# A change to a kernel

A Trainium2 kernel in raw Bass. Each change is traced through the code before it is run; then its result is given, and at the end why.

## The inputs

The reference program's inputs, by name, type and shape:

~~~text
x: float32 [50000, 128]
src: int32 [25000]
dst: int32 [25000]
edge_attr_64: float32 [25000, 64]
edge_weight: float32 [25000]
L0_gnn_W1: float32 [128, 128]
L0_gnn_b1: float32 [128]
L0_gnn_W2: float32 [128, 128]
L0_gnn_b2: float32 [128]
L1_gnn_Wqk: float32 [128, 128]
L1_gnn_bqk: float32 [128]
L1_gnn_Wv: float32 [128, 128]
L1_gnn_bv: float32 [128]
L1_gnn_Wo: float32 [128, 128]
L1_gnn_bo: float32 [128]
L1_gnn_gamma: float32 [128]
L1_gnn_beta: float32 [128]
L2_gnn_We1: float32 [320, 32]
L2_gnn_be1: float32 [32]
L2_gnn_We2: float32 [32, 128]
L2_gnn_be2: float32 [128]
L2_gnn_Wn1: float32 [256, 64]
L2_gnn_bn1: float32 [64]
L2_gnn_Wn2: float32 [64, 128]
L2_gnn_bn2: float32 [128]
L3_gnn_W: float32 [128, 128]
L3_gnn_b: float32 [128]
L3_gnn_gamma: float32 [128]
L3_gnn_beta: float32 [128]
~~~

## The kernel

This version passes the check below. Parts that the changes do not touch are left out, as marked.

~~~python
import math
from contextlib import ExitStack, contextmanager
import concourse.bass as bass
from concourse import mybir
F32 = mybir.dt.float32
BF16 = mybir.dt.bfloat16
F16 = mybir.dt.float16
I32 = mybir.dt.int32
ALU = mybir.AluOpType
ACT = mybir.ActivationFunctionType
AX_X = mybir.AxisListType.X
P = 128
D = 128
# ... lines 14 to 16 left out
G = 4
NT = 200
EP = NT * P
NGE = NT // G
LOW_STEP = 2 * G * P
NHI, LO_BITS, NLO = 98, 9, 512
NN = NHI * NLO
# ... lines 24 to 26 left out
NGN = NN // (P * G)
HW = D + 8
XW = D + HW
COPY = 4096
TW = 132
RW = 260
# ... lines 33 to 46 left out
Z_COLS = Z_VALID + NGE
def pipeline(eng, n, parts, slots=2):
    parts = [(p + (0,))[:3] for p in parts]
    deep = max(lag for _, lag, _ in parts)
    looped = (n - deep) // slots * slots
    def step(k):
        for part, lag, more in parts:
            if 0 <= k - lag < n + more:
                part(k - lag, (k - lag) % slots)
    for k in range(deep):
        step(k)
    with eng.Fori(0, looped - slots + 1, slots) as i:
        for k in range(deep, deep + slots):
            for part, lag, _ in parts:
                part(i + (k - lag), (k - lag) % slots)
    for k in range(deep + looped, max(n + lag + more for _, lag, more in parts)):
        step(k)
# ... lines 64 to 89 left out
def build(nc, t, debug):
    root = ExitStack()
    with root:
        def dram(name, shape):
            return nc.dram_tensor(name, shape, F32, kind="ExternalOutput" if debug else "Internal").ap()
        meta_d = dram("meta_d", (NN, 8))
        sum1_d = dram("sum1_d", (NN + G * P, D))
        x1_d = dram("x1_d", (NX, D))
        n_d = dram("n_d", (NN, XW))
        sum_d = dram("sum_d", (NGE * P, G * P))
        src_d = dram("src_d", (EP,))
# ... lines 101 to 107 stand in the diff
        def sb(name, shape, dt=F32, ctx=root):
            return ctx.enter_context(nc.sbuf_tensor(f"{name}_{stage[0]}", shape, dt))
        def sem(name):
            return nc.alloc_semaphore(f"{name}_{stage[0]}")
        @contextmanager
        def phase():
# ... lines 114 to 128 left out
        table_src = sb("table_src", [P, NT], I32)
# ... lines 130 to 144 left out
        urow = sb("urow", [1, 2 * TW])
# ... lines 146 to 151 left out
        passed = {n: sem("passed_" + n) for n in ("pool", "dve", "act", "pe", "sp")}
        def hold(name, eng, s, value):
            eng.wait_ge(s, value)
            eng.sem_inc(passed[name], 1)
        def rows_of(table, g, width, first=0):
            return table[bass.ds(g * (G * P) + first, G * P), 0:width].rearrange("(j p) f -> p j f", p=P)
# ... lines 158 to 165 left out
        def summing_parts(dve, st, tmp, root, rs, nb, link, mixed, rooted, inverted, scaled):
# ... lines 167 to 197 left out
        def gather(pool, out, table, index, s):
            pool.indirect_dma_start(out=out, out_offset=None, in_=table,
                                    in_offset=bass.IndirectOffsetOnAxis(ap=index, axis=0)).then_inc(s, 16)
# ... lines 201 to 204 left out
        with phase() as c:
# ... lines 206 to 215 left out
            before = sb("before", [NT // 2, 2], I32, c)
# ... lines 217 to 234 left out
            neg, root, rs, nb = (sb(n, [P, 2, G], F32, c) for n in ("neg", "root", "rs", "nb"))
# ... lines 236 to 254 left out
            loads, zeroed, zero_ready, vec, columns_ps, columns_in, weights_ps, act_link, rows_out, x_copied, \
                hot_ready, lows_ready, hot_used, deg_ready, root_ready, totals_ready, offsets_ps, meta_ready, meta_out, \
                groups_ready, cols_ready, cols_ps, set_up, firsts_ready = (sem(n) for n in (
# ... lines 258 to 260 left out
            ms_in = [sem(f"ms_in{s}") for s in range(2)]
            q = [{n: sem(f"c{conv}_{n}") for n in (
# ... lines 263 to 266 left out
            er_in, bc_in, sums_out, sums_back, bcd_in, bcs_in = (
                [[sem(f"c{conv}_{n}{s}") for s in range(2)] for conv in range(2)]
# ... lines 269 to 294 left out
            with nc.Block() as block:
                @block.sync
                def _(sp):
# ... lines 298 to 306 left out
                    for s in range(2):
                        for conv in range(2):
                            sp.sem_inc(sums_out[conv][s], 16)
                    sp.wait_ge(rows_out, 48)
                    def stages(conv):
                        e = q[conv]
                        def load_bc(g, s):
# ... lines 314 to 338 left out
                    sp.wait_ge(zeroed, 16 * (NN // (P * 28) + 1))
# ... lines 340 to 342 left out
                def _(pool):
# ... lines 344 to 350 left out
                    def stages(conv):
# ... lines 352 to 363 left out
                        if conv == 0:
                            pool.wait_ge(zeroed, 16 * (NN // (P * 28) + 1))
                        else:
                            pool.wait_ge(x_copied, 16 * (NX // COPY))
                        def scatter(g, s):
# ... lines 369 to 378 left out
                            pool.sem_inc(e["landed"], 1)
                        pool.sem_inc(e["landed"], 2)
# ... lines 381 to 384 left out
                def _(pe):
# ... lines 386 to 407 left out
                    pe.sem_inc(hot_used, 2)
                    pe.wait_ge(set_up, 1)
# ... lines 410 to 421 left out
                    def stages(conv):
                        e = q[conv]
                        pe.sem_inc(e["sums_ps"], 2)
                        pe.sem_inc(e["he_ps"], 2)
                        pe.sem_inc(e["comb_ps"], 2)
# ... lines 427 to 480 left out
                def _(act):
# ... lines 482 to 495 left out
                    act.dma_start(sum1_d[NN:NN + G * P, :].rearrange("(p r) f -> p (r f)", p=P), zero_rows[:, 0:G * D]).then_inc(
# ... lines 497 to 502 left out
                    act.wait_ge(set_up, 1)
                    def signs(g, s):
                        hold("act", act, hot_used, g + 1)
                        for j in range(G):
                            last = nc.scalar.activation(lows[:, s, 0, j, :], iota[:, :], ACT.Sign,
                                                        bias=split["ls"][:, bass.ds(g * G + j, 1)])
                        last.then_inc(lows_ready, 1)
                    def stages(conv):
                        e = q[conv]
                        act.sem_inc(e["h_ready"], 2)
                        act.sem_inc(e["sums_in"], 2)
                        act.sem_inc(e["he_ready"], 1)
                        act.sem_inc(e["add_ready"], 2)
# ... lines 516 to 563 left out
                def _(dve):
# ... lines 565 to 578 left out
                    nc.vector.tensor_scalar(edge_cols[:, 0, 64:64 + NGE], dstF[:, G:NT + 1:G], last_row, None, ALU.mult).then_inc(
# ... lines 580 to 590 left out
                    dve.sem_inc(groups_ready, 1)
# ... lines 592 to 609 left out
                    dve.sem_inc(set_up, 1)
# ... lines 611 to 624 left out
                    dve.sem_inc(firsts_ready, 1)
# ... lines 626 to 692 left out
                    def stages(conv):
                        e = q[conv]
                        dve.sem_inc(e["mask_ready"], 2)
                        dve.sem_inc(e["reach_ready"], 2)
                        dve.sem_inc(e["combine_ready"], 2)
# ... lines 698 to 712 left out
                        def scales(g, s):
# ... lines 714 to 716 left out
                            nc.vector.tensor_tensor(nb[:, s, :], neg[:, s, :], rs[:, s, :], ALU.mult).then_inc(e["scaled"], 1)
# ... lines 718 to 755 left out
                        if conv == 0:
# ... lines 757 to 759 left out
                            dve.sem_inc(cols_ready, 1)
                            finalize()
                            dve.wait_ge(zeroed, 16 * (NN // (P * 28) + 1))
# ... lines 763 to 765 left out
                        def reached(g, s):
# ... lines 767 to 776 left out
                            if conv == 0:
# ... lines 778 to 784 left out
                                dve.sem_inc(e["combine_ready"], 1)
# ... lines 786 to 817 left out
        with phase() as c:
# ... lines 819 to 824 left out
            root, rs, nb = (sb(n, [P, S8, G], F32, c) for n in ("root", "rs", "nb"))
# ... lines 826 to 829 left out
            sum_link, mixed, rooted, inverted, scaled, summed, set_up, set_link, of_ready, x1_ps, h_ready, tail_ready, row_ready = (sem(f"nd_{n}") for n in (
                    "sum_link", "mixed", "rooted", "inverted", "scaled", "summed", "set_up", "set_link", "of_ready", "x1_ps",
                    "h_ready", "tail_ready", "row_ready"))
            rows_in, stored = ([sem(f"nd_{n}{s}") for s in range(S8)] for n in ("rows_in", "stored"))
            with nc.Block() as block:
                @block.sync
                def _(sp):
                    for s in range(S8):
                        sp.sem_inc(stored[s], 16)
                    def load(g, s):
                        sp.wait_ge(stored[s], (g - s) * 2 + 16)
                        sp.dma_start(T[:, s, :, HW:XW], node_rows_of(x1_d, g, D)).then_inc(rows_in[s], 16)
                        sp.dma_start(mt[:, s, :, :], node_rows_of(meta_d, g, 8)).then_inc(rows_in[s], 16)
                    def store(g, s):
                        hold("sp", sp, row_ready, g + S8 + 1)
                        sp.wait_ge(tail_ready, g + 1)
                        sp.dma_start(node_rows_of(n_d, g, XW), T[:, s, :, :]).then_inc(stored[s], 16)
                    pipeline(sp, NGN, [(load, 0), (store, 5)], S8)
                    for s in range(S8):
                        sp.wait_ge(stored[s], 16 * ((NGN - s + S8 - 1) // S8) + 16)
                @block.vector
                def _(dve):
# ... lines 852 to 855 left out
                    nc.vector.scalar_tensor_tensor(out=last_bias[:, :], in0=he_last[1][:, :], scalar=not_bias[:, :],
                                                   in1=only_bias[:, :], op0=ALU.mult, op1=ALU.add).then_inc(set_up, 1)
                    dve.sem_inc(row_ready, S8)
# ... lines 859 to 869 left out
                    differences, squares, total, inverse, weighting, offset = summing_parts(
                        dve, st, tmp, root, rs, nb, sum_link, mixed, rooted, inverted, scaled)
                    pipeline(dve, NGN, [(stats, 0), (inverse, 1), (rows_summed, 0), (differences, 0), (offset, 1), (squares, 0),
                                        (total, 0), (biased, 2)], S8)
                @block.scalar
                def _(act):
                    act.preload_act_table(ACT.Sqrt)
                    act.wait_ge(set_up, 1)
                    def of(g, s):
                        hold("act", act, row_ready, g + 1)
# ... lines 880 to 884 left out
                    def relus(g, s):
                        act.wait_ge(scaled, g + 1)
                        for j in range(G):
                            last = nc.scalar.activation(T[:, s, j, 0:D], bank[s][:, j * P:(j + 1) * P], ACT.Relu,
                                                        bias=nb[:, s, j:j + 1], scale=rs[:, s, j:j + 1])
                        last.then_inc(h_ready, 1)
                    roots = rooting(act, tmp, root, mixed, rooted)
                    pipeline(act, NGN, [(of, 0), (relus, 2), (roots, 1), (tails, 1)], S8)
                @block.tensor
                def _(pe):
# ... lines 895 to 901 left out
                                                    of_group[0:NGN + 1, s, :], start=False, stop=True, skip_group_check=True)
                        last.then_inc(x1_ps, 1)
                    pipeline(pe, NGN, [(x1, 0)], S8)
        with phase() as c:
            S8 = 8
            xs = sb("xs", [P, S8, G, XW], F32, c)
# ... lines 908 to 913 stand in the diff
            st = sb("st", [P, S8, B + G, 6], F32, c)
            tmp = sb("tmp", [P, 2, 3, B + G], F32, c)
            root, rs, nb = (sb(n, [P, S8, B + G], F32, c) for n in ("root", "rs", "nb"))
            sum_link, mixed, rooted, inverted = (sem(f"at_{n}") for n in ("sum_link", "mixed", "rooted", "inverted"))
            hdT, attT = (sb(n, [P, 2, G * P], F32, c) for n in ("hdT", "attT"))
            junk = sb("junk", [P, G, D + 1], F32, c)
            score, e, rden = (sb(n, [P, S8, G], F32, c) for n in ("score", "e", "rden"))
            same = sb("same", [P, 4, G, P], F32, c)
            sums = sb("sums", [P, 4, G, TW], F32, c)
            summed2, scaled, indexed, weighted, hdT_ps, hdT_in, r_ps, clip_link, score_ready, \
                e_ready, same_ready, sum_ps, sum_in, set_up, attT_ps, attT_in, o_ps, o_used, rden_ready, row_link, z_ready, \
                x2_link, x2_ready = (sem(f"at_{n}") for n in (
                    "summed2", "scaled", "indexed", "weighted", "hdT_ps", "hdT_in", "r_ps",
                    "clip_link", "score_ready", "e_ready", "same_ready", "sum_ps", "sum_in", "set_up", "attT_ps",
                    "attT_in", "o_ps", "o_used", "rden_ready", "row_link", "z_ready", "x2_link", "x2_ready"))
            rows_in = [sem(f"at_rows_in{s}") for s in range(S8)]
            first_in = [sem(f"at_first_in{s}") for s in range(4)]
            nb_link, n_summed, nz_ready, nx_link, nx_ready = (sem(f"at_{n}") for n in (
                "nb_link", "n_summed", "nz_ready", "nx_link", "nx_ready"))
            n_in, n_stored = ([sem(f"at_{n}{s}") for s in range(4)] for n in ("n_in", "n_stored"))
            bc_in, stored = ([sem(f"at_{n}{s}") for s in range(4)] for n in ("bc_in", "stored"))
            hdT_p, rp, sum_p, attT_p, o_p = bank[0], [bank[1], bank[2]], bank[3], bank[4], [bank[5], bank[6]]
            def count8(g, s, dmas):
                return (g - s) * (2 * dmas) + 16 * dmas
            def count4(g, s):
                return (g - s % 4) * 4 + 16
            def chunk_of(table, g, width):
                return table[bass.ds(g * (B * P), B * P), 0:width].rearrange("(p j) f -> p j f", p=P)
            with nc.Block() as block:
                @block.gpsimd
                def _(pool):
                    pool.wait_ge(set_up, 1)
                    def src_used(g, s):
                        hold("pool", pool, sum_in, g * G + G + 1)
                    def dst_used(g, s):
                        hold("pool", pool, x2_ready, g + 1)
                    def rows(g, s):
                        for j in range(G):
                            edges = g * G + j
                            gather(pool, xs[:, s, j, :], n_d, srcI[:, edges:edges + 1], rows_in[s])
                            gather(pool, xd[:, s, j, :], n_d, dstI[:, edges:edges + 1], rows_in[s])
                    def exps(g, s):
                        hold("pool", pool, score_ready, g + 2)
                        nc.gpsimd.tensor_tensor(e[:, s, :], base[:, :], score[:, s, :], ALU.pow).then_inc(e_ready, 1)
                    unrolled(NGE, [(exps, 3), (src_used, S8), (dst_used, S8), (rows, 0)], S8)
                @block.sync
                def _(sp):
                    def bc_used(g, s):
                        sp.wait_ge(same_ready, g + 1)
                    def load_bc(g, s):
                        sp.dma_start(bc[:, s % 4, :], dst_d[bass.ds(g * (G * P), G * P)].partition_broadcast(P)).then_inc(
                            bc_in[s % 4], 16)
                    def first_used(g, s):
# ... lines 967 to 972 stand in the diff
                    def load_nodes(g, s):
                        sp.wait_ge(n_stored[s % 4], count4(g, s))
                        sp.dma_start(nt[:, s % 4, :, :], chunk_of(n_d, g, XW)).then_inc(n_in[s % 4], 16)
# ... lines 976 to 989 stand in the diff
                    dve.sem_inc(score_ready, 1)
                    dve.sem_inc(o_used, 2)
                    for s in range(4):
                        dve.sem_inc(stored[s], 16)
                        dve.sem_inc(n_stored[s], 16)
                    def indices(g, s):
                        dve.wait_ge(rows_in[s], count8(g, s, 2 * G))
                        nc.vector.tensor_copy(table_src[:, bass.ds(g * G, G)], xs[:, s, :, D + M_INDEX])
                        nc.vector.tensor_copy(table_dst[:, bass.ds(g * G, G)], xd[:, s, :, D + M_INDEX])
                        nc.vector.tensor_copy(ginv_dst[:, bass.ds(g * G, G)], xd[:, s, :, D + M_GINV])
                        nc.vector.tensor_copy(w_src[:, bass.ds(g * G, G)], xs[:, s, :, D + M_GINV])
                    def scores(g, s):
                        dve.wait_ge(r_ps, g + 1)
                        for j in range(G):
                            last = nc.vector.scalar_tensor_tensor(
                                out=junk[:, j, :], in0=rp[j // 2][:, (j % 2) * TW:(j % 2) * TW + D + 1], scalar=float(D) ** -0.5,
                                in1=xs[:, s, j, 0:D + 1], op0=ALU.mult, op1=ALU.mult, accum_out=score[:, s, j:j + 1])
# ... lines 1007 to 1009 left out
                    def sames(g, s):
                        dve.wait_ge(bc_in[s % 4], count4(g, s))
                        equal_rows(same[:, s % 4, :, :], bc[:, s % 4, :], g).then_inc(same_ready, 1)
# ... lines 1013 to 1035 left out
                    def added(g, s):
                        dve.wait_ge(stored[s % 4], count4(g, s))
# ... lines 1038 to 1041 left out
                    differences, squares, total, inverse, weighting, offset = summing_parts(
                        dve, st, tmp, root, rs, nb, sum_link, mixed, rooted, inverted, scaled)
                    def nodes_biased(g, s):
                        dve.wait_ge(n_in[s % 4], count4(g, s))
# ... lines 1046 to 1062 left out
                    pipeline(dve, NGE, [(nodes_biased, 1, -1), (denominator, 6), (inverse, 2, late), (attended, 6), (offset, 2, late),
# ... lines 1064 to 1068 left out
                def _(act):
                    act.preload_act_table(ACT.Sqrt)
                    act.wait_ge(set_up, 1)
# ... lines 1072 to 1080 left out
                    def total(j):
                        def part(g, s):
                            act.wait_ge(sum_ps, g * G + j + 1)
                            nc.scalar.activation(sums[:, s % 4, j, 0:D + 1], sum_p[:, 0:D + 1], ACT.Copy).then_inc(sum_in, 1)
# ... lines 1085 to 1088 left out
                    def normed(g, s):
                        act.wait_ge(scaled, g + late + 1)
                        at = (s + late) % S8
                        for j in range(G):
                            last = nc.scalar.activation(hd[:, s, j, :], hd[:, s, j, :], ACT.Identity,
                                                        bias=nb[:, at, B + j:B + j + 1],
# ... lines 1095 to 1097 left out
                    def nodes_normed(half):
                        def part(g, s):
                            act.wait_ge(scaled, g + 1)
                            for j in range(half * G, half * G + G):
                                last = nc.scalar.activation(nt[:, s % 4, j, 0:D], nt[:, s % 4, j, 0:D], ACT.Identity,
                                                            bias=nb[:, s, j:j + 1], scale=rs[:, s, j:j + 1])
# ... lines 1104 to 1109 left out
                def _(pe):
                    pe.wait_ge(set_up, 1)
# ... lines 1112 to 1124 left out
                    def total(j):
                        def part(g, s):
                            if j == 0:
                                pe.wait_ge(same_ready, g + 1)
                                pe.wait_ge(first_in[s % 4], count4(g, s))
# ... lines 1130 to 1148 left out
                    pipeline(pe, NGE, [(total(0), 4), (product, 2), (total(1), 4), (attended, 5), (total(2), 4),
                                       (transposes, 1), (total(3), 4), (output, 5)], S8)
        with phase() as c:
# ... lines 1152 to 1155 left out
            xs, hs, sums = (sb(n, [P, 4, G, D], F32, c) for n in ("xs", "hs", "sums"))
# ... lines 1157 to 1161 left out
            root, rs, nb = (sb(n, [P, S8, norms], F32, c) for n in ("root", "rs", "nb"))
            sum_link, mixed, rooted, inverted = (sem(f"mlp_{n}") for n in ("sum_link", "mixed", "rooted", "inverted"))
# ... lines 1164 to 1168 left out
            same = sb("same", [P, 2, G, P], F32, c)
            x3 = sb("x3", [P, 4, G, D], F32, c)
            nx = sb("nx", [P, 4, B, D], F32, c)
            nv = sb("nv", [P, 4, B, TW], F32, c)
            nm = sb("nm", [P, 4, B, 8], F32, c)
            nd_ready = sem("mlp_nd_ready")
            n_summed, n_summed3, nh_ready, nx_ready, tails_ready, nv_ready = (sem(f"mlp_{n}") for n in (
                "n_summed", "n_summed3", "nh_ready", "nx_ready", "tails_ready", "nv_ready"))
            n_in, nx_stored, nv_stored = ([sem(f"mlp_{n}{s}") for s in range(4)] for n in ("n_in", "nx_stored", "nv_stored"))
            summed, scaled, h_ready, hT_ps, hsT_in, hdT_in, hid_ps, hid_in, msg_ps, msg_in, \
                nhid_ps, nhid_in, nmsg_ps, nmsg_in, same_ready, sum_ps, sum_in, set_up, r_link, x3_ready = (
                    sem(f"mlp_{n}") for n in (
                        "summed", "scaled", "h_ready", "hT_ps", "hsT_in", "hdT_in",
                        "hid_ps", "hid_in", "msg_ps", "msg_in", "nhid_ps", "nhid_in", "nmsg_ps", "nmsg_in", "same_ready",
                        "sum_ps", "sum_in", "set_up", "r_link", "x3_ready"))
            tail_link, weighted = sem("mlp_tail_link"), sem("mlp_weighted")
            rows_in = [sem(f"mlp_rows_in{s}") for s in range(S8)]
            ef_in, bc_in, stored = ([sem(f"mlp_{n}{s}") for s in range(4)] for n in ("ef_in", "bc_in", "stored"))
            first_in = [sem(f"mlp_first_in{s}") for s in range(4)]
            hs_p, hd_p, hid_p, msg_p, nhid_p, nmsg_p, sum_p = bank[0], bank[1], bank[2], bank[3], bank[4], bank[5], bank[6]
            def count4(g, s, dmas=1):
                return (g - s % 4) * (4 * dmas) + 16 * dmas
            def chunk_of(table, g, first, width):
                return table[bass.ds(g * (B * P), B * P), first:first + width].rearrange("(p j) f -> p j f", p=P)
            def count8(g, s, dmas):
                return (g - s) * (2 * dmas) + 16 * dmas
            with nc.Block() as block:
                @block.gpsimd
                def _(pool):
                    pool.wait_ge(set_up, 1)
                    def src_used(g, s):
                        hold("pool", pool, h_ready, g + 1)
                    def dst_used(g, s):
                        hold("pool", pool, x3_ready, g + 1)
                    def rows(g, s):
                        for j in range(G):
                            edges = g * G + j
                            gather(pool, xs[:, s % 4, j, :], x2_d, table_src[:, edges:edges + 1], rows_in[s])
                            gather(pool, xd[:, s, j, :], x2_d, table_dst[:, edges:edges + 1], rows_in[s])
                    unrolled(NGE, [(src_used, 4), (dst_used, S8), (rows, 0)], S8)
                @block.sync
                def _(sp):
# ... lines 1211 to 1214 left out
                    def bc_used(g, s):
                        sp.wait_ge(same_ready, g + 1)
                    def load_bc(g, s):
                        sp.dma_start(bc[:, s % 4, :], dst_d[bass.ds(g * (G * P), G * P)].partition_broadcast(P)).then_inc(
                            bc_in[s % 4], 16)
                    def first_used(g, s):
                        hold("sp", sp, sum_in, g * G + G + 1)
                    def load_first(g, s):
# ... lines 1223 to 1237 stand in the diff
                        sp.dma_start(chunk_of(r_d, g, D, TW), nv[:, s % 4, :, :]).then_inc(nv_stored[s % 4], 16)
                        sp.dma_start(chunk_of(v_d, g, 0, TW), nv[:, s % 4, :, :]).then_inc(nv_stored[s % 4], 16)
                    pipeline(sp, NGE, [(load_nodes, 0, -1), (ef_used, 5), (load_ef, 1), (bc_used, 6), (load_bc, 2), (first_used, 8), (load_first, 4),
# ... lines 1241 to 1247 stand in the diff
                    nc.vector.memset(nhid[64:65, :, :], 1.0)
                    nc.vector.memset(nv[:, :, :, D + 2:TW], 0.0)
                    nc.vector.tensor_copy(own_tail[:, :, 1], seg_end[:, :])
                    nc.vector.tensor_tensor(w_src[:, :], w_src[:, :], ew[:, :], ALU.mult)
                    nc.vector.tensor_tensor(rg_dst[:, :], ginv_dst[:, :], seg_end[:, :], ALU.mult).then_inc(tail_link, 1)
                    dve.wait_ge(tail_link, 1)
                    nc.vector.tensor_tensor(own_tail[:, :, 0], rg_dst[:, :], ginv_dst[:, :], ALU.mult).then_inc(tail_link, 1)
                    dve.wait_ge(tail_link, 2)
                    nc.vector.memset(st[:, :, :, :], 0.0)
                    nc.vector.memset(sums[:, 3, G - 1, :], 0.0).then_inc(sum_in, 1)
                    dve.wait_ge(sum_in, 1)
                    dve.sem_inc(set_up, 1)
# ... lines 1260 to 1266 stand in the diff
                        for j in range(G):
                            nc.vector.bn_stats(st[:, s, j, :], xs[:, s % 4, j, :])
                        for j in range(G):
                            last = nc.vector.bn_stats(st[:, s, G + j, :], xd[:, s, j, :])
                        last.then_inc(summed, 1)
# ... lines 1272 to 1274 left out
                    def sames(g, s):
                        dve.wait_ge(bc_in[s % 4], count4(g, s))
                        equal_rows(same[:, s % 2, :, :], bc[:, s % 4, :], g).then_inc(same_ready, 1)
                    def own(g, s):
                        dve.wait_ge(stored[s % 4], count4(g, s))
                        nc.vector.tensor_tensor(x3[:, s % 4, :, :], xd[:, s, :, :], hd[:, s, :, :], ALU.add).then_inc(r_link, 1)
                    def with_sums(g, s):
                        dve.wait_ge(r_link, g + 1)
                        dve.wait_ge(sum_in, g * G + G + 1)
                        nc.vector.tensor_tensor(x3[:, s % 4, :, :], x3[:, s % 4, :, :], sums[:, s % 4, :, :], ALU.add).then_inc(x3_ready, 1)
                    def nodes_stats(g, s):
                        dve.wait_ge(n_in[s % 4], count4(g, s, 2))
                        for j in range(B):
                            last = nc.vector.bn_stats(st[:, s, 2 * G + j, :], nx[:, s % 4, j, :])
                        last.then_inc(n_summed, 1)
                    def nodes_h2(g, s):
                        dve.wait_ge(scaled, g + 1)
                        dve.wait_ge(nv_stored[s % 4], count4(g, s, 2))
                        for j in range(BD):
                            last = nc.vector.tensor_scalar(nv[:, s % 4, j, 0:D], nx[:, s % 4, j, :], rs[:, s, 2 * G + j:2 * G + j + 1],
                                                           nb[:, s, 2 * G + j:2 * G + j + 1], ALU.mult, ALU.add)
                        last.then_inc(nd_ready, 1)
                    def nodes_added(g, s):
                        dve.wait_ge(nd_ready, g + 1)
                        dve.wait_ge(nh_ready, g + 1)
                        nc.vector.scalar_tensor_tensor(out=nx[:, s % 4, :, :], in0=nv[:, s % 4, :, 0:D], scalar=0.0, in1=nx[:, s % 4, :, :],
                                                       op0=ALU.max, op1=ALU.add).then_inc(nx_ready, 1)
                    def tails(g, s):
                        dve.wait_ge(nv_stored[s % 4], count4(g, s, 2))
                        nc.vector.tensor_copy(nv[:, s % 4, :, D:D + 2], nm[:, s % 4, :, M_Q:M_BARE + 1]).then_inc(tails_ready, 1)
                    def nodes_stats3(g, s):
                        dve.wait_ge(nx_ready, g + 1)
                        for j in range(B):
                            last = nc.vector.bn_stats(st[:, (s + late) % S8, C3 + j, :], nx[:, s % 4, j, :])
# ... lines 1309 to 1315 left out
                    differences, squares, total, inverse, weighting, offset = summing_parts(
                        dve, st, tmp, root, rs, nb, sum_link, mixed, rooted, inverted, scaled)
# ... lines 1318 to 1320 left out
                    pipeline(dve, NGE, [(inverse, 2), (hdT_copy, 4), (weigh, 2 + late, -1), (own, 7), (weighed, 2 + late, -1),
# ... lines 1322 to 1325 left out
                def _(act):
                    act.preload_act_table(ACT.Sqrt)
                    act.wait_ge(set_up, 1)
                    def relus(g, s):
                        act.wait_ge(scaled, g + 1)
                        for k, x, h in ((0, xs[:, s % 4, :, :], hs[:, s % 4, :, :]), (G, xd[:, s, :, :], hd[:, s, :, :])):
                            for j in range(G):
                                last = nc.scalar.activation(h[:, j, :], x[:, j, :], ACT.Relu, bias=nb[:, s, k + j:k + j + 1],
# ... lines 1334 to 1338 left out
                    def hidden(g, s):
                        act.wait_ge(hid_ps, g + 1)
                        nc.scalar.activation(hid[:, s % 2, :], hid_p[0:32, :], ACT.Relu, bias=C["be1"][0:32, :]).then_inc(hid_in, 1)
                    def message(g, s):
                        act.wait_ge(msg_ps, g + 1)
                        nc.scalar.activation(msg[:, s % 2, :], msg_p[:, :], ACT.Relu, bias=C["be2"][:, :]).then_inc(msg_in, 1)
                    def nhidden(g, s):
                        act.wait_ge(nhid_ps, g + 1)
                        nc.scalar.activation(nhid[0:64, s % 2, :], nhid_p[0:64, :], ACT.Relu, bias=C["bn1"][0:64, :]).then_inc(nhid_in, 1)
                    def nmessage(g, s):
                        act.wait_ge(nmsg_ps, g + 1)
                        nc.scalar.activation(nmsg[:, s % 2, :, :].rearrange("p j f -> p (j f)"), nmsg_p[:, :],
                                             ACT.Relu).then_inc(nmsg_in, 1)
                    def total(j):
                        def part(g, s):
                            act.wait_ge(sum_ps, g * G + j + 1)
                            nc.scalar.activation(sums[:, s % 4, j, :], sum_p[:, 0:D], ACT.Copy).then_inc(sum_in, 1)
                        return part
                    def nodes_h2(g, s):
                        act.wait_ge(scaled, g + 1)
                        act.wait_ge(nv_stored[s % 4], count4(g, s, 2))
                        for j in range(BD, B):
                            last = nc.scalar.activation(nv[:, s % 4, j, 0:D], nx[:, s % 4, j, :], ACT.Identity,
                                                        bias=nb[:, s, 2 * G + j:2 * G + j + 1], scale=rs[:, s, 2 * G + j:2 * G + j + 1])
                        last.then_inc(nh_ready, 1)
                    def nodes_v(g, s):
# ... lines 1365 to 1367 left out
                        for j in range(B):
                            last = nc.scalar.activation(nv[:, s % 4, j, 0:D], nx[:, s % 4, j, :], ACT.Relu,
                                                        bias=nb[:, at, C3 + j:C3 + j + 1], scale=rs[:, at, C3 + j:C3 + j + 1])
                        last.then_inc(nv_ready, 1)
                    roots = rooting(act, tmp, root, mixed, rooted)
                    pipeline(act, NGE, [(hsT_copy, 4), (total(0), 6), (nodes_h2, 2, -1), (nhidden, 5), (total(1), 6), (hidden, 4),
# ... lines 1374 to 1376 left out
                def _(pe):
                    pe.wait_ge(set_up, 1)
# ... lines 1379 to 1384 left out
                    def hidden(g, s):
# ... lines 1386 to 1389 left out
                        hold("pe", pe, ef_in[s % 4], count4(g, s))
# ... lines 1391 to 1406 left out
                    def total(j):
                        def part(g, s):
                            if j == 0:
                                pe.wait_ge(same_ready, g + 1)
                                pe.wait_ge(first_in[s % 4], count4(g, s))
                                pe.wait_ge(nmsg_in, g + 1)
                            before = sums[:, s % 4, j - 1, :] if j else sums[:, (s - 1) % 4, G - 1, :]
                            pe.wait_ge(sum_in, g * G + j + 1)
                            nc.tensor.matmul(sum_p[:, 0:D], same[:, s % 2, j, :], nmsg[:, s % 2, j, :], start=True, stop=False)
                            nc.tensor.matmul(sum_p[:, 0:D], carry[:, s % 4, j, :], before, start=False, stop=True).then_inc(sum_ps, 1)
                        return part
                    pipeline(pe, NGE, [(total(0), 6), (nhidden, 5), (total(1), 6), (hidden, 4), (total(2), 6),
# ... lines 1419 to 1426 stand in the diff
            nv_in = [sem(f"gc_nv_in{s}") for s in range(4)]
            st = sb("st", [P, S8, 2 * G, 6], F32, c)
            tmp = sb("tmp", [P, 2, 3, 2 * G], F32, c)
            root, rs, nb = (sb(n, [P, S8, 2 * G], F32, c) for n in ("root", "rs", "nb"))
            bc = sb("bc", [P, 4, G * P], F32, c)
            same = sb("same", [P, 4, G, P], F32, c)
            sums = sb("sums", [P, 4, G, TW], F32, c)
            slot_free, set_up, summed, sum_link, mixed, rooted, inverted, weighted, scaled, tails_ready, h_ready, same_ready, sum_ps, sum_in, \
                v_ready, gram_done, gram_zero = (
                sem(f"gc_{n}") for n in (
                    "slot_free", "set_up", "summed", "sum_link", "mixed", "rooted", "inverted", "weighted", "scaled", "tails_ready",
                    "h_ready", "same_ready", "sum_ps", "sum_in", "v_ready", "gram_done", "gram_zero"))
            src_in, dst_in, scattered = ([sem(f"gc_{n}{s}") for s in range(S8)] for n in ("src_in", "dst_in", "scattered"))
            bc_in = [sem(f"gc_bc_in{s}") for s in range(4)]
            first_in = [sem(f"gc_first_in{s}") for s in range(4)]
            sum_p = bank[4]
            def count8(g, s, dmas):
                return (g - s) * (2 * dmas) + 16 * dmas
            def count4(g, s):
                return (g - s % 4) * 4 + 16
            with nc.Block() as block:
                @block.gpsimd
                def _(pool):
                    pool.wait_ge(set_up, 1)
                    def written(g, s):
                        hold("pool", pool, scattered[s], count8(g, s, G))
                        hold("pool", pool, gram_done, g + 1)
                    def rows(g, s):
# ... lines 1455 to 1461 stand in the diff
                            edges = g * G + j
                            pool.indirect_dma_start(out=r_d, out_offset=bass.IndirectOffsetOnAxis(ap=out_row[:, edges:edges + 1], axis=0),
                                                    in_=rd[:, s, j, :], in_offset=None).then_inc(scattered[s], 16)
                    unrolled(NGE, [(written, S8), (rows, 0), (scatter, 6)], S8)
                @block.sync
# ... lines 1467 to 1473 stand in the diff
                        sp.dma_start(bc[:, s % 4, :], dst_d[bass.ds(g * (G * P), G * P)].partition_broadcast(P)).then_inc(
                            bc_in[s % 4], 16)
                    def first_used(g, s):
                        hold("sp", sp, sum_in, g * G + G + 1)
                    def load_first(g, s):
                        load_carry(sp, g, s).then_inc(first_in[s % 4], 16)
                    def load_nodes(g, s):
                        sp.wait_ge(nodes_done, g + 1)
                        sp.dma_start(nv[:, s % 4, :, :], v_d[bass.ds(g * (B * P), B * P), :].rearrange("(p j) f -> p j f", p=P)).then_inc(
                            nv_in[s % 4], 16)
                    pipeline(sp, NGE, [(bc_used, 4), (load_bc, 0), (first_used, 4), (load_first, 0), (load, 0), (load_nodes, 0, -1)], S8)
# ... lines 1485 to 1491 stand in the diff
                    dve.wait_ge(sum_in, 1)
                    dve.sem_inc(set_up, 1)
                    dve.sem_inc(nodes_done, 4)
                    def stats(g, s):
                        dve.wait_ge(src_in[s], count8(g, s, G))
                        dve.wait_ge(dst_in[s], count8(g, s, 1))
                        for j in range(G):
                            nc.vector.bn_stats(st[:, s, j, :], xs[:, s, j, 0:D])
                        for j in range(G):
                            last = nc.vector.bn_stats(st[:, s, G + j, :], rd[:, s, j, 0:D])
# ... lines 1502 to 1504 left out
                    differences, squares, total, inverse, weighting, offset = summing_parts(
                        dve, st, tmp, root, rs, nb, sum_link, mixed, rooted, inverted, scaled)
# ... lines 1507 to 1509 left out
                    def tails(g, s):
                        nc.vector.tensor_copy(rd[:, s, :, V_SUM:V_COUNT + 1], own_tail[:, bass.ds(g * G, G), :]).then_inc(tails_ready, 1)
                    def sames(g, s):
                        dve.wait_ge(bc_in[s % 4], (g - s % 4) * 4 + 16)
                        for j in range(G):
                            to = bc[:, s % 4, j * P:(j + 1) * P]
                            last = nc.vector.tensor_scalar(same[:, s % 4, j, :], to, dstF[:, bass.ds(g * G + (j + 1), 1)],
                                                           w_src[:, bass.ds(g * G + j, 1)], ALU.is_equal, ALU.mult)
                        last.then_inc(same_ready, 1)
                    def own(g, s):
                        dve.wait_ge(tails_ready, g + 1)
                        dve.wait_ge(sum_in, g * G + G + 1)
                        for j in range(G):
                            last = nc.vector.scalar_tensor_tensor(
                                out=rd[:, s, j, D:2 * D + 1], in0=sums[:, s % 4, j, 0:D + 1], scalar=rg_dst[:, bass.ds(g * G + j, 1)],
                                in1=rd[:, s, j, D:2 * D + 1], op0=ALU.mult, op1=ALU.add)
                        last.then_inc(v_ready, 1)
                    pipeline(dve, NGE, [(inverse, 2), (weigh, 2), (own, 5), (weighed, 2), (offset, 2), (stats, 1), (sames, 2), (rows_summed, 1),
                                        (differences, 1), (tails, 2), (squares, 1), (total, 1)], S8)
                    dve.wait_ge(gram_done, NGE)
# ... lines 1530 to 1532 left out
                def _(act):
                    act.preload_act_table(ACT.Sqrt)
                    act.wait_ge(set_up, 1)
                    def total(j):
                        def part(g, s):
                            act.wait_ge(sum_ps, g * G + j + 1)
                            nc.scalar.activation(sums[:, s % 4, j, 0:D + 1], sum_p[:, 0:D + 1], ACT.Copy).then_inc(sum_in, 1)
                        return part
# ... lines 1541 to 1547 stand in the diff
                                                        scale=rs[:, s, G + j:G + j + 1])
                        last.then_inc(h_ready, 1)
                    roots = rooting(act, tmp, root, mixed, rooted)
                    pipeline(act, NGE, [(total(0), 3), (total(1), 3), (relus, 2), (total(2), 3), (total(3), 3), (roots, 1)], S8)
                @block.tensor
                def _(pe):
# ... lines 1554 to 1557 left out
                                     skip_group_check=True)
                    def total(j):
                        def part(g, s):
                            if j == 0:
                                pe.wait_ge(same_ready, g + 1)
                                pe.wait_ge(h_ready, g + 1)
# ... lines 1564 to 1570 stand in the diff
                    def moments(j):
                        def part(g, s):
                            if j == 0:
                                pe.wait_ge(v_ready, g + 1)
                            v = rd[:, s, j, D:V_COUNT + 1]
                            nc.tensor.matmul(bank[7][:, 0:D + 2], v[:, 0:D], v, start=False, stop=False, skip_group_check=True)
# ... lines 1577 to 1581 left out
                    def node_moments(j):
                        def part(g, s):
                            if j == 0:
                                pe.wait_ge(nv_in[s % 4], count4(g, s))
# ... lines 1586 to 1591 left out
                    pipeline(pe, NGE, [p for j in range(G) for p in ((total(j), 3), (moments(j), 7), (node_moments(j), 2, -1))], S8)
# ... lines 1593 to 1595 left out
        with phase() as c:
# ... lines 1597 to 1599 left out
            rows_ps, rows_ready, y_ps, z_ready, e_ps, link, var_ready, pow_done = (sem(f"bn_{n}") for n in ("rows_ps", "rows_ready", "y_ps", "z_ready", "e_ps", "link", "var_ready", "pow_done"))
# ... lines 1601 to 1644 left out
        with phase() as c:
# ... lines 1646 to 1649 left out
            wT_ps, wT_in, y_ps, y_used, link2, y_ready = (sem(f"out_{n}") for n in (
                "wT_ps", "wT_in", "y_ps", "y_used", "link2", "y_ready"))
            rows_in = [sem(f"out_rows_in{s}") for s in range(S8)]
            stored = [sem(f"out_stored{s}") for s in range(S8)]
            with nc.Block() as block:
                @block.sync
                def _(sp):
                    for s in range(S8):
                        sp.sem_inc(stored[s], 16)
                    def load(g, s):
                        sp.wait_ge(stored[s], (g - s) * 2 + 16)
                        sp.dma_start(r[:, s, :, :], node_rows_of(r_d, g, RW)).then_inc(rows_in[s], 16)
# ... lines 1662 to 1678 left out
                def _(act):
# ... lines 1680 to 1683 left out
                    def store(g, s):
                        act.wait_ge(y_ready, g + 1)
                        act.dma_start(node_rows_of(t["out"], g, D), y[:, s, :, :]).then_inc(stored[s], 16)
                    pipeline(act, NGN, [(to_sbuf, 0), (store, 2)], S8)
                    for s in range(S8):
                        act.wait_ge(stored[s], 16 * ((NGN - s + S8 - 1) // S8) + 16)
                @block.vector
                def _(dve):
                    dve.sem_inc(y_used, 2)
# ... lines 1693 to 1753 left out
~~~

## The check

Each version is built for the chip and then run in the instruction-level simulator with its race detector on. The run must end, and the outputs must be finite and agree with the reference within bounds. A version can fail by a data race, a semaphore race, a deadlock, NaN or inf, wrong values, a read of memory that it has not written, or a refusal by the build. The simulator fills memory that was never written with NaN and refuses most reads of bytes that still belong to an earlier tile.

## Change 1, to the kernel above

~~~diff
--- before.py
+++ after.py
@@ -101,7 +101,6 @@
         dst_d = dram("dst_d", (EP,))
         first_d = dram("first_d", (EP,))
         x2_d = dram("x2_d", (NN + EP, D))
-        x3_d = dram("x3_d", (NN + EP, D))
         v_d = dram("v_d", (NN, TW))
         r_d = dram("r_d", (NN + EP, RW))
         stage = [0]
@@ -908,6 +907,8 @@
             xd = sb("xd", [P, S8, G, XW], F32, c)
             hd = xd[:, :, :, 0:D]
             x2 = sb("x2", [P, 4, G, D], F32, c)
+            clear = sb("clear", [P, G, TW], F32, c)
+            cleared = sem("at_cleared")
             B, late = 2 * G, 5
             nt = sb("nt", [P, 4, B, XW], F32, c)
             bc = sb("bc", [P, 4, G * P], F32, c)
@@ -967,6 +968,10 @@
                         hold("sp", sp, sum_in, g * G + G + 1)
                     def load_first(g, s):
                         load_carry(sp, g, s).then_inc(first_in[s % 4], 16)
+                    sp.wait_ge(set_up, 1)
+                    def clear_v(g, s):
+                        sp.dma_start(r_d[bass.ds(g * (G * P) + NN, G * P), D:RW].rearrange("(j p) f -> p j f", p=P),
+                                     clear[:, :, :]).then_inc(cleared, 16)
                     def store(g, s):
                         sp.wait_ge(x2_ready, g + 1)
                         sp.dma_start(rows_of(x2_d, g, D, NN), x2[:, s % 4, :, :]).then_inc(stored[s % 4], 16)
@@ -976,14 +981,16 @@
                     def store_nodes(g, s):
                         sp.wait_ge(nx_ready, g + 1)
                         sp.dma_start(chunk_of(x2_d, g, D), nt[:, s % 4, :, 0:D]).then_inc(n_stored[s % 4], 16)
-                    pipeline(sp, NGE, [(bc_used, 4), (load_bc, 0), (load_nodes, 0, -1), (first_used, 6), (load_first, 2), (store, 8),
+                    pipeline(sp, NGE, [(bc_used, 4), (load_bc, 0), (load_nodes, 0, -1), (first_used, 6), (load_first, 2), (clear_v, 2), (store, 8),
                                        (store_nodes, 3, -1)], S8)
+                    sp.wait_ge(cleared, 16 * NGE)
                     for s in range(4):
                         sp.wait_ge(n_stored[s], 16 * ((NGE - 1 - s + 3) // 4) + 16)
                         sp.wait_ge(stored[s], 16 * ((NGE - s + 3) // 4) + 16)
                 @block.vector
                 def _(dve):
                     nc.vector.memset(st[:, :, :, :], 0.0)
+                    nc.vector.memset(clear[:, :, :], 0.0)
                     nc.vector.memset(sums[:, 3, G - 1, :], 0.0).then_inc(sum_in, 1)
                     dve.wait_ge(sum_in, 1)
                     dve.sem_inc(set_up, 1)
@@ -1223,15 +1230,14 @@
                         load_carry(sp, g, s).then_inc(first_in[s % 4], 16)
                     def store(g, s):
                         sp.wait_ge(x3_ready, g + 1)
-                        sp.dma_start(rows_of(x3_d, g, D, NN), x3[:, s % 4, :, :]).then_inc(stored[s % 4], 16)
+                        sp.dma_start(rows_of(r_d, g, D, NN), x3[:, s % 4, :, :]).then_inc(stored[s % 4], 16)
                     def load_nodes(g, s):
                         hold("sp", sp, nv_ready, g + 1)
-                        hold("sp", sp, nx_stored[s % 4], count4(g, s, 2))
+                        hold("sp", sp, nx_stored[s % 4], count4(g, s))
                         sp.dma_start(nx[:, s % 4, :, :], chunk_of(x2_d, g, 0, D)).then_inc(n_in[s % 4], 16)
                         sp.dma_start(nm[:, s % 4, :, :], chunk_of(meta_d, g, 0, 8)).then_inc(n_in[s % 4], 16)
                     def store_x3(g, s):
                         sp.wait_ge(nx_ready, g + 1)
-                        sp.dma_start(chunk_of(x3_d, g, 0, D), nx[:, s % 4, :, :]).then_inc(nx_stored[s % 4], 16)
                         sp.dma_start(chunk_of(r_d, g, 0, D), nx[:, s % 4, :, :]).then_inc(nx_stored[s % 4], 16)
                     def store_v(g, s):
                         sp.wait_ge(nv_ready, g + 5)
@@ -1241,7 +1247,7 @@
                                        (store_x3, 3, -1), (store_v, 4, -1), (store, 8)], S8)
                     for s in range(4):
                         sp.wait_ge(stored[s], 16 * ((NGE - s + 3) // 4) + 16)
-                        sp.wait_ge(nx_stored[s], 32 * ((NGE - 1 - s + 3) // 4) + 32)
+                        sp.wait_ge(nx_stored[s], 16 * ((NGE - 1 - s + 3) // 4) + 16)
                         sp.wait_ge(nv_stored[s], 32 * ((NGE - 1 - s + 3) // 4) + 32)
                 @block.vector
                 def _(dve):
@@ -1260,7 +1266,7 @@
                     dve.sem_inc(nv_ready, 4)
                     for s in range(4):
                         dve.sem_inc(stored[s], 16)
-                        dve.sem_inc(nx_stored[s], 32)
+                        dve.sem_inc(nx_stored[s], 16)
                         dve.sem_inc(nv_stored[s], 32)
                     def stats(g, s):
                         dve.wait_ge(rows_in[s], count8(g, s, 2 * G))
@@ -1419,8 +1425,9 @@
                                        (nmessage, 5), (message, 4), (total(3), 6), (transposes, 3)], S8)
         with phase() as c:
             S8 = 8
-            xs = sb("xs", [P, S8, G, TW], F32, c)
+            xs = sb("xs", [P, S8, G, RW], F32, c)
             rd = sb("rd", [P, S8, G, RW], F32, c)
+            h = sb("h", [P, 4, G, TW], F32, c)
             B = 2 * G
             nv = sb("nv", [P, 4, B, TW], F32, c)
             nodes_done = sem("gc_nodes_done")
@@ -1455,7 +1462,7 @@
                         pool.sem_inc(slot_free, 1)
                         for j in range(G):
                             edges = g * G + j
-                            gather(pool, xs[:, s, j, 0:D], x3_d, table_src[:, edges:edges + 1], src_in[s])
+                            gather(pool, xs[:, s, j, :], r_d, table_src[:, edges:edges + 1], src_in[s])
                     def scatter(g, s):
                         hold("pool", pool, v_ready, g + 1)
                         for j in range(G):
@@ -1467,7 +1474,7 @@
                 def _(sp):
                     def load(g, s):
                         sp.wait_ge(slot_free, g + 1)
-                        sp.dma_start(rd[:, s, :, 0:D], rows_of(x3_d, g, D, NN)).then_inc(dst_in[s], 16)
+                        sp.dma_start(rd[:, s, :, 0:D], rows_of(r_d, g, D, NN)).then_inc(dst_in[s], 16)
                     def bc_used(g, s):
                         sp.wait_ge(same_ready, g + 1)
                     def load_bc(g, s):
@@ -1485,7 +1492,7 @@
                 @block.vector
                 def _(dve):
                     nc.vector.memset(bank[7][:, :], 0.0)
-                    nc.vector.memset(xs[:, :, :, D:TW], 1.0)
+                    nc.vector.memset(h[:, :, :, D:TW], 1.0)
                     nc.vector.memset(rd[:, :, :, V_COUNT + 1:RW], 0.0)
                     nc.vector.memset(bank[1][:, :], 0.0).then_inc(gram_zero, 1)
                     nc.vector.memset(sums[:, 3, G - 1, :], 0.0).then_inc(sum_in, 1)
@@ -1541,7 +1548,7 @@
                     def relus(g, s):
                         act.wait_ge(scaled, g + 1)
                         for j in range(G):
-                            nc.scalar.activation(xs[:, s, j, 0:D], xs[:, s, j, 0:D], ACT.Relu, bias=nb[:, s, j:j + 1],
+                            nc.scalar.activation(h[:, s % 4, j, 0:D], xs[:, s, j, 0:D], ACT.Relu, bias=nb[:, s, j:j + 1],
                                                  scale=rs[:, s, j:j + 1])
                         for j in range(G):
                             last = nc.scalar.activation(rd[:, s, j, D:2 * D], rd[:, s, j, 0:D], ACT.Relu, bias=nb[:, s, G + j:G + j + 1],
@@ -1564,7 +1571,7 @@
                                 pe.wait_ge(first_in[s % 4], count4(g, s))
                             before = sums[:, s % 4, j - 1, 0:D + 1] if j else sums[:, (s - 1) % 4, G - 1, 0:D + 1]
                             pe.wait_ge(sum_in, g * G + j + 1)
-                            nc.tensor.matmul(sum_p[:, 0:D + 1], same[:, s % 4, j, :], xs[:, s, j, 0:D + 1], start=True, stop=False)
+                            nc.tensor.matmul(sum_p[:, 0:D + 1], same[:, s % 4, j, :], h[:, s % 4, j, 0:D + 1], start=True, stop=False)
                             nc.tensor.matmul(sum_p[:, 0:D + 1], carry[:, s % 4, j, :], before, start=False,
                                              stop=True).then_inc(sum_ps, 1)
                         return part
~~~

### Trace

1. Hunks in order.
 - `x3_d` is removed.
 - Attention allocates `clear` [128,4,132] and semaphore `cleared`.
 - Its sp block gains `sp.wait_ge(set_up, 1)`, `clear_v` at lag 2, and an end wait on `cleared`.
 - DVE memsets `clear`.
 - MLP: `store` and `store_x3` write only `r_d`; the `nx_stored` counts go from two DMAs to one (hold, end wait, initial credit).
 - Graph phase: `xs` widens from TW to RW; `h` [128,4,4,132] is new.
 - The gather reads whole `r_d` rows, and `load` reads `r_d` columns 0:128.
 - The memset of ones, the relu output and the matmul moving operand shift to `h`.

2. Is every `x3_d` use gone? The printed uses were two MLP stores, the gather and `load`; all are replaced. The marked gaps are unchanged lines and cannot be checked.

3. `clear_v` shapes: destination `r_d[g*512+50176 : +512, 128:260]` rearranged to [128,4,132]; source [128,4,132]. They match. For g=0 the rows are 50176..50687. For g=49 they end at 50176+25600=75776, which is the table's row count NN+EP. The lag of 2 leaves `deep` at 8; looped = 42//8*8 = 40. k=8..47 loops over groups 6..45; the head does 0..5 and the tail 46..49. All 50 groups are covered once.

4. Is `clear` filled before sp reads it? DVE issues the memsets of `st`, `clear`, then `sums` with `.then_inc(sum_in, 1)`, waits `sum_in` 1, then increments `set_up`. The Trainium skill describes VectorE as a strict FIFO in which the next operation starts after the pipe drains, so the last memset's completion covers the one before. sp waits on `set_up`. Could that wait block a cycle? DVE's prelude before `set_up` waits only on its own `sum_in`. It closes there.

5. `cleared`: 50 DMAs add 16 each, 800. The only wait is `16 * NGE` = 800, the full total, so no partial completion can satisfy it. `clear` is never rewritten, so sharing one semaphore costs nothing.

6. MLP `nx_stored`: credit 16. `count4(0,0)`=16, `count4(4,0)`=4*4+16=32, met after the store of group 0. Middle, g=24: 112 = 16+6*16, six stores (0,4,..,20). End, s=0: 16*((49+3)//4)+16 = 16*13+16 = 224; groups 0,4,..,48 are 13 stores, 208+16 = 224. For s=1: 16*12+16 = 208, stores 1..45 are 12. Balanced, and the surviving store is the one that reads `nx` before its slot reloads.

7. Is any byte of a gathered `r_d` row unwritten? Node rows: 0:128 by `store_x3`, 128:260 by `store_v` (`chunk_of(r_d, g, D, TW)`, 128+132=260), 49 groups of 1024 = 50176 = NN. Inside `nv`, columns 0:128 come from relu, 128:130 from `tails`, 130:132 from the memset. Edge rows: 0:128 by MLP `store` over 50 groups, 128:260 by `clear_v`. All bytes are written, and the end waits of both phases drain these stores.

8. Graph-phase gather: `xs[:, s, j, :]` is 260 wide, matching a full row of `r_d`. `stats` uses `xs[..., 0:D]`. Each group posts 4*16 on `src_in[s]`; `count8(8,0,4)` = 8*8+64 = 128, two full groups. Unchanged.

9. `h` has four slots where `xs` had eight. Can relu of g+4 overwrite what PE still reads for g? ACT runs `total(3)` of g at k=g+3 after `sum_ps` >= 4g+4, and relu of g+4 at k=g+6. PE raises `sum_ps` on the carry matmul issued after the one that reads `h`; matmuls complete in program order per the Trainium skill. So slot 0 for g=4 is written at k=6, after `sum_ps` 4 was seen at k=3. Closed. Read side: PE waits `h_ready` g+1. Column 128 is the memset 1.0, ordered by `set_up`; relu writes 0:128 only.

10. Reuse of `xs`: `written(g)` waits `scattered` of g; that scatter waits `v_ready`, which follows `sum_in`, the matmuls, and `h_ready`. Stats precede `scaled`, hence relu. Both readers of `xs` are finished by then.

11. Space. Graph phase: xs 33280, rd 33280, h 8448, nv 16896, st 1536, tmp 192, root/rs/nb 768, bc 8192, same 8192, sums 8448: 119232 bytes. Attention's printed tiles come to about 150.9 kB, `clear` adding 2112. Root tables are partly unseen, but the graph phase stays well under attention.

12. The riskiest point: `r_d` is now read by gathers and by `load` while `scatter` writes it. At k=20 pool gathers group 20 and scatters group 14; the `v_ready` wait between them does not cover that gather, and sharing a queue is not enough to order these two. So do rows coincide? `table_src` holds `M_INDEX`. `x2_d` and `x3_d` had the same NN+EP layout, so the index should name a node row for a node with no edges, else the row of its last edge. Scatter's `out_row` is built on a left-out line. The last phase reads node rows of `r_d`, and `seg_end` marks segment ends, which suggests end edges go to their node's row and other edges to a spare row NN+edge. Under that reading the scatter hits nodes that have edges and non-end edge rows, while the gather hits bare nodes and end-edge rows: disjoint.

13. `load` of g against scatters: scatter of g follows from data loaded by `load` of g; scatters of other groups touch other edge rows or node rows, which `load` never reads. At g=20, rows 60416..60927 meet only scatter 20, ordered after it. The passing kernel already keeps many scatters into `r_d` in flight, so overlap by whole table would have applied among those also, though that does not decide the cross-queue pair.

14. Weighing: counts, shapes, initialisation and the `h` ring all close. The riskiest access is the gather from `r_d` beside the scatter; `bass.IndirectOffsetOnAxis(ap=out_row[...])` separates the rows only if `out_row` is as step 12 infers. A pass is the more likely forecast, with a DRAM data race on `r_d` as the alternative.

Verdict before the run: it passes the check (chance of passing: 66 in 100).

### Result

The version passed the check. It also gave the right result on a Trainium2 chip.

## Why change 1 passed

A near version produced NaN or inf:

~~~text
NonfiniteError: r_d has 6336 nan elements, 19.038461538461537% of the runs that the gather moves
~~~

From that version to this one:

~~~diff
--- before.py
+++ after.py
@@ -908,4 +908,6 @@
             hd = xd[:, :, :, 0:D]
             x2 = sb("x2", [P, 4, G, D], F32, c)
+            clear = sb("clear", [P, G, TW], F32, c)
+            cleared = sem("at_cleared")
             B, late = 2 * G, 5
             nt = sb("nt", [P, 4, B, XW], F32, c)
@@ -967,4 +969,8 @@
                     def load_first(g, s):
                         load_carry(sp, g, s).then_inc(first_in[s % 4], 16)
+                    sp.wait_ge(set_up, 1)
+                    def clear_v(g, s):
+                        sp.dma_start(r_d[bass.ds(g * (G * P) + NN, G * P), D:RW].rearrange("(j p) f -> p j f", p=P),
+                                     clear[:, :, :]).then_inc(cleared, 16)
                     def store(g, s):
                         sp.wait_ge(x2_ready, g + 1)
@@ -976,6 +982,7 @@
                         sp.wait_ge(nx_ready, g + 1)
                         sp.dma_start(chunk_of(x2_d, g, D), nt[:, s % 4, :, 0:D]).then_inc(n_stored[s % 4], 16)
-                    pipeline(sp, NGE, [(bc_used, 4), (load_bc, 0), (load_nodes, 0, -1), (first_used, 6), (load_first, 2), (store, 8),
+                    pipeline(sp, NGE, [(bc_used, 4), (load_bc, 0), (load_nodes, 0, -1), (first_used, 6), (load_first, 2), (clear_v, 2), (store, 8),
                                        (store_nodes, 3, -1)], S8)
+                    sp.wait_ge(cleared, 16 * NGE)
                     for s in range(4):
                         sp.wait_ge(n_stored[s], 16 * ((NGE - 1 - s + 3) // 4) + 16)
@@ -984,4 +991,5 @@
                 def _(dve):
                     nc.vector.memset(st[:, :, :, :], 0.0)
+                    nc.vector.memset(clear[:, :, :], 0.0)
                     nc.vector.memset(sums[:, 3, G - 1, :], 0.0).then_inc(sum_in, 1)
                     dve.wait_ge(sum_in, 1)
~~~

The gather now moves whole 260-wide rows: `gather(pool, xs[:, s, j, :], r_d, table_src[...], src_in[s])`. The removed one moved 128 columns of `x3_d`. Every row that `table_src` names must therefore be written in columns 128:260 as well.

Node rows get those columns from `store_v`. Edge rows get only 0:128 from the MLP `store`, and `scatter` comes later. The line that fills the rest is `clear_v`, rows 50176 to 75775, columns `D:RW`, all 50 groups, drained by `sp.wait_ge(cleared, 16 * NGE)`, which is 800. Its source is zeroed before `dve.sem_inc(set_up, 1)`, on which sp waits.

The near version lacks exactly these lines. Its message fits: 6336 / 132 = 48 rows, and 6336 / 33280 (128 × 260) is 19.038 percent. So 48 of the 128 rows of one gather, likely edge rows, had NaN in their last 132 columns.

The rule, that moved elements must be finite, comes from the message, with the check's NaN fill. In the printed lines `stats` and `relus` read `xs` only in 0:D, so on a chip the unwritten columns would likely do no harm; that is not run. The passing version gave the right result on the chip.

The trace in hindsight. Step 7 decided it: edge-row columns "128:260 by `clear_v`", backed by the coverage in step 3, the zeroing in step 4 and the total of 800 in step 5. Step 4's conclusion held, but its reason is too strong: the Trainium skill's page "VectorE: DVE Perf Modes" says that an operation that is not held starts before the pipe has drained, and that the drain is not a data-visibility fence. The run with the race detector is what shows this order accepted.

Step 14 ranked another access as riskiest, the gather beside `scatter`. Step 12 closed that by inferring the contents of `out_row`, which a left-out line builds, and step 13 applied the same reading to `load`. The pass shows no race reported on the simulated data, and the near message shows that gathers do reach rows with unwritten tails, as step 12 supposed for edge rows. The contents of `out_row` remain unprinted. Step 2 also could not see the gaps; the build's acceptance settles that no use of `x3_d` remains.

To carry over. When a gather is widened to whole rows of a merged DRAM table, list for each kind of row it can name the store that fills each column range, and the wait that drains that store before the first gather, even for columns that no later instruction reads.
